# A change to a kernel

A Trainium2 kernel in Tile for eight cores. Each change is traced through the code before it is run; then its result is given, and at the end why.

## The inputs

From the reference program:

~~~python
kernel_name = 'mk_adaln_d1_jaxref_r4_f95c16'
~~~

The reference program's inputs, by name, type and shape, before any split over the cores:

~~~text
L0_attn_u: bfloat16 [1, 2048, 512]
L0_attn_in_proj_w: bfloat16 [2320, 512]
L0_attn_conv_w: bfloat16 [1280, 4]
L0_attn_conv_b: bfloat16 [1280]
L0_attn_dt_bias: bfloat16 [16]
L0_attn_A_log: bfloat16 [16]
L0_attn_D_skip: bfloat16 [16]
L0_attn_norm_w: bfloat16 [1024]
L0_attn_out_proj_w: bfloat16 [512, 1024]
L0_ffn_w_gate: bfloat16 [512, 2048]
L0_ffn_w_up: bfloat16 [512, 2048]
L0_ffn_w_down: bfloat16 [2048, 512]
L0_c: bfloat16 [1, 512]
L0_wmod: bfloat16 [512, 3072]
~~~

## The kernel

This version passes the check below.

~~~python
import numpy as np
import concourse.bass as bass
import concourse.tile as tile
from concourse import mybir
import ml_dtypes
BF = mybir.dt.bfloat16
F32 = mybir.dt.float32
AF = mybir.ActivationFunctionType
OP = mybir.AluOpType
ALL = [list(range(8))]
def input_shard_spec():
    return {"L0_wmod": (None, ("core_a", "core_b", "hbm"))}
def _consts():
    i = np.arange(128)
    ident = np.eye(128)
    neg = np.where(i[None, :] < i[:, None], -1e30, 0.0)
    q, a = i // 16, i % 16
    mk = ((a[:, None] == a[None, :]) & (q[:, None] < q[None, :])).astype(np.float64)
    id3 = np.zeros((128, 16))
    for h in range(16):
        id3[[h, 64 + h, 96 + h], h] = 1.0
    tri = (i[:, None] <= i[None, :]).astype(np.float64)
    cb = np.concatenate([ident, tri, neg, mk, id3], axis=1).astype(ml_dtypes.bfloat16)
    j8 = np.arange(8)
    aw = np.concatenate([q[None, :] < j8[:, None], j8[:, None] < j8[None, :]], axis=1).astype(np.float32)
    s3 = np.zeros((24, 8), np.float32)
    for r in range(8):
        s3[3 * r:3 * r + 3, r] = 1.0
    return cb, aw, s3
def kernel(tc, ins, outs):
    nc = tc.nc
    V, S, G, T, SP = nc.vector, nc.scalar, nc.gpsimd, nc.tensor, nc.sync
    u = ins["L0_attn_u"]
    w_in = ins["L0_attn_in_proj_w"]
    w_out = ins["L0_attn_out_proj_w"]
    out = outs[0]
    cbn, awn, s3n = _consts()
    cb_d = nc.inline_tensor(cbn, "const_bf")
    aw_d = nc.inline_tensor(awn, "const_aw")
    s3_d = nc.inline_tensor(s3n, "const_s3")
    nz_d = nc.inline_tensor(np.repeat((np.arange(8) != 0).astype(np.float32), 128).reshape(8, 128, 1), "const_nz")
    import contextlib
    es = contextlib.ExitStack()
    with es:
        cp = es.enter_context(tc.tile_pool(name="cp", bufs=1))
        ep_es = contextlib.ExitStack()
        ep = ep_es.enter_context(tc.tile_pool(name="ep", bufs=1, side="right"))
        pp = es.enter_context(tc.tile_pool(name="pp", bufs=6, space=bass.MemoryType.PSUM))
        pa = es.enter_context(tc.tile_pool(name="pa", bufs=2, space=bass.MemoryType.PSUM))
        def ps(dt=F32, n=512):
            return pp.tile([128, n], dt, tag="b", name="psb")
        def pacc():
            return pa.tile([128, 512], F32, tag="a", name="psa")
        es.enter_context(tc.manual_schedule())
        XTa = cp.tile([128, 8, 2, 128], BF, name="XTa")
        XTb = cp.tile([128, 8, 2, 128], BF, name="XTb")
        ZT = cp.tile([128, 8, 4, 128], BF, name="ZT")
        woT = cp.tile([128, 8, 512], BF, name="woT")
        mall = cp.tile([24, 384], F32, name="mall")
        dall = cp.tile([8, 16], F32, name="dall")
        Sx = cp.tile([128, 1024], BF, name="Sx")
        Pin = cp.tile([128, 1024], BF, name="Pin")
        every = cp.tile([128, 2, 8, 512], BF, name="every")
        cc = es.enter_context(tc.collective(
            replica_groups=ALL, sems=12,
            shared_outs=[t[:] for t in (XTa, XTb, ZT, woT, mall, dall, Sx, Pin, every)]))
        sem_i = [0]
        def bcast(dst, src, **pat):
            sem = cc.sems[sem_i[0]]
            sem_i[0] += 1
            inc = cc.remote_dma_broadcast_einops(dst, src, remote_sem=sem, **pat)
            cc.wait_inc(sem, inc, acquire=[dst])
        ccol = cp.tile([128, 4], BF, name="ccol")
        wm = cp.tile([128, 4, 384], BF, name="wm")
        cb = cp.tile([128, 528], BF, name="cb")
        ident, neg, mk, id3 = cb[:, 0:128], cb[:, 256:384], cb[:, 384:512], cb[:, 512:528]
        cwr = cp.tile([10, 512], BF, name="cwr")
        hv = cp.tile([128, 3, 16], BF, name="hv")
        wn = cp.tile([128, 4, 512], BF, name="wn")
        wnd = cp.tile([16, 512], BF, name="wnd")
        xm = cp.tile([128, 2, 512], BF, name="xm")
        xh = cp.tile([128, 512], BF, name="xh")
        nz = cp.tile([128, 1], F32, name="nz")
        s3 = cp.tile([24, 8], F32, name="s3")
        aw = cp.tile([8, 136], F32, name="aw")
        cbr = cp.tile([1, 1280], BF, name="cbr")
        nw = cp.tile([128, 1], BF, name="nw")
        won = cp.tile([128, 4, 128], BF, name="won")
        wg = cp.tile([128, 4, 2048], BF, name="wg")
        wu = cp.tile([128, 4, 2048], BF, name="wu")
        wd = cp.tile([128, 16, 512], BF, name="wd")
        SP.dma_start(cb[:, 0:128], cb_d[:, 0:128])
        SP.dma_start(cwr[:], ins["L0_attn_conv_w"][:, :].rearrange("(t p) k -> t (p k)", p=128))
        S.dma_start(ccol[:], ins["L0_c"][0, :].rearrange("(k p) -> p k", p=128))
        S.dma_start(wm[:], ins["L0_wmod"][:, :].rearrange("(k p) n -> p k n", p=128))
        S.preload_act_table_set("natural_log_exp_and_others")
        G.dma_start(s3[:], s3_d[:, :])
        G.dma_start(hv[:, 0, :], ins["L0_attn_dt_bias"][:].partition_broadcast(128))
        G.dma_start(hv[:, 1, :], ins["L0_attn_A_log"][:].partition_broadcast(128))
        G.dma_start(cb[:, 128:528], cb_d[:, 128:528])
        G.dma_start(hv[:, 2, :], ins["L0_attn_D_skip"][:].partition_broadcast(128))
        pid = SP.partition_id()
        V.memset(xh[:], 0.0)
        SP.dma_start(wn[:, 0, :], w_in[bass.ds(pid * 128 + 1024, 128), :])
        SP.dma_start(xm[:], u[0, bass.ds(pid * 256, 256), :].rearrange("(t p) d -> p t d", p=128))
        SP.dma_start(xh[0:3, :], u[0, bass.ds((pid * 256 + 2045) % 2048, 3), :])
        SP.dma_start(wn[:, 2:4, :], w_in[2048:2304, :].rearrange("(t p) k -> p t k", p=128))
        SP.dma_start(wnd[:], w_in[2304:2320, :])
        SP.dma_start(nz[:], nz_d[bass.ds(pid, 1), :, :].rearrange("a p o -> (a p) o"))
        SP.dma_start(wn[:, 1, :], w_in[bass.ds(pid * 128, 128), :])
        SP.dma_start(cbr[:], ins["L0_attn_conv_b"][:].unsqueeze(0))
        SP.dma_start(won[:], w_out[:, bass.ds(pid * 128, 128)].rearrange("(t p) k -> p t k", p=128))
        SP.dma_start(nw[:], ins["L0_attn_norm_w"][bass.ds(pid * 128, 128)].unsqueeze(1))
        SP.dma_start(aw[:], aw_d[:, :])
        M0 = ep.tile([128, 16, 256], BF, name="M0")
        wup = M0[:, 0:2, :].rearrange("p h l -> p (h l)")
        V.memset(wup, 0.0)
        epsc = cp.tile([128, 1], F32, name="epsc")
        V.memset(epsc[:], 1e-5)
        ones_bf = cp.tile([128, 128], BF, name="ones_bf")
        V.memset(ones_bf[:], 1.0)
        dA3 = cp.tile([128, 2, 128], F32, name="dA3")
        V.memset(dA3[:], 0.0)
        cf = ep.tile([128, 256], F32, name="cf")
        V.memset(cf[:, 128:256], 1.0)
        TRI, TRI1, ONES = cf[:, 0:256], cf[:, 0:128], cf[:, 128:256]
        pw = pacc()
        def warm(n):
            for _ in range(n):
                T.matmul(pw[:], wup[:, 0:128], wup, start=True, stop=True)
        diag = ep.tile([128, 40, 128], BF, name="diag")
        cwf = cp.tile([128, 10, 4], F32, name="cwf")
        warm(5)
        pcw = ps(BF, 1024)
        for k in range(4):
            T.transpose(pcw[:, k * 10:k * 10 + 10], cwr[:, k:512:4], ident[0:10, 0:10])
        V.tensor_copy(cwf[:].rearrange("p t k -> p k t"), pcw[:, 0:40].rearrange("p (k t) -> p k t", k=4))
        def mk_diag(i0, i1, eng=0):
            for i in range(i0, i1):
                w = cwf[:, i // 4, i % 4:i % 4 + 1]
                if eng == 0:
                    V.tensor_scalar(diag[:, i, :], ident, w, None, OP.mult)
                else:
                    S.activation(diag[:, i, :], ident, AF.Copy, scale=w)
        ce = cp.tile([128, 4], F32, name="ce")
        S.activation(ce[:], ccol[:], AF.Exp, scale=-1.0)
        mk_diag(0, 9, 1)
        V.tensor_scalar(ce[:], ce[:], 1.0, None, OP.add)
        mk_diag(32, 33)
        V.reciprocal(ce[:], ce[:])
        mk_diag(33, 34)
        scf = cp.tile([128, 4], F32, name="scf")
        sc = cp.tile([128, 4, 3], BF, name="sc")
        V.tensor_tensor(scf[:], ccol[:], ce[:], OP.mult)
        mk_diag(34, 35)
        V.tensor_copy(sc[:, :, 0], scf[:])
        mk_diag(35, 36)
        V.tensor_tensor(scf[:], scf[:], sc[:, :, 0], OP.subtract)
        mk_diag(36, 37)
        V.tensor_copy(sc[:, :, 1], scf[:])
        mk_diag(37, 38)
        V.tensor_tensor(scf[:], scf[:], sc[:, :, 1], OP.subtract)
        mk_diag(38, 39)
        V.tensor_copy(sc[:, :, 2], scf[:])
        mk_diag(39, 40)
        warm(3)
        pm_ = ps()
        for k in range(4):
            T.matmul(pm_[0:3, 0:384], sc[:, k, :], wm[:, k, :], start=(k == 0), stop=(k == 3))
        mrow = cp.tile([3, 384], F32, name="mrow")
        def w_transpose(src, m, dst, eng):
            p = ps(BF, 1024)
            for k in range(4):
                T.transpose(p[:, k * 128:k * 128 + m], src[:, k * 128:(k + 1) * 128], ident[0:m, 0:m])
            v = p[:, 0:512].rearrange("p (k m) -> p k m", k=4)[:, :, 0:m]
            if eng == 0:
                V.tensor_copy(dst, v)
            else:
                S.copy(dst, v)
        xTm = cp.tile([128, 4, 128], BF, name="xTm")
        zTm = cp.tile([128, 4, 128], BF, name="zTm")
        wTl = cp.tile([128, 4, 272], BF, name="wTl")
        S.copy(mrow[:], pm_[0:3, 0:384])
        bcast(mall[:], mrow[:], repeat="R p f -> S (R p) f")
        w_transpose(wn[:, 0, :], 128, xTm[:], 1)
        bcast(XTa[:], xTm[:, 0:2, :], repeat="R p k c -> S p R k c")
        bcast(XTb[:], xTm[:, 2:4, :], repeat="R p k c -> S p R k c")
        def rsqrt(dst, src, scale=1.0):
            S.activation(dst, src, AF.Ln, bias=epsc[:, 0:1], scale=scale)
            S.activation(dst, dst, AF.Exp, scale=-0.5)
        xs = [xm[:, 0, :], xm[:, 1, :], xh[:]]
        mv = cp.tile([128, 3, 2], F32, name="l1mv")
        rs1 = cp.tile([128, 3], F32, name="l1rs")
        st = cp.tile([128, 3, 6], F32, name="l1st")
        xns = [cp.tile([128, 512], BF, name="xn%d" % i) for i in range(3)]
        for i in range(2):
            V.bn_stats(st[:, i, :], xs[i])
            V.bn_aggr(mv[:, i, :], st[:, i, :])
        rsqrt(rs1[:, 0:2], mv[:, 0:2, 1])
        V.bn_stats(st[:, 2, :], xs[2])
        V.bn_aggr(mv[:, 2, :], st[:, 2, :])
        rsqrt(rs1[:, 2:3], mv[:, 2:3, 1])
        for i in range(3):
            V.tensor_scalar(xns[i][:], xs[i], mv[:, i, 0:1], rs1[:, i:i + 1], OP.subtract, OP.mult)
        w_transpose(wn[:, 2, :], 128, wTl[:, :, 0:128], 1)
        w_transpose(wn[:, 3, :], 128, wTl[:, :, 128:256], 0)
        w_transpose(wnd[:], 16, wTl[:, :, 256:272], 0)
        w_transpose(wn[:, 1, :], 128, zTm[:], 1)
        bcast(ZT[:], zTm[:], repeat="R p k c -> S p R k c")
        G.memset(wg[0:1, 0, 0:1], 0.0)
        SP.dma_start(wg[:], ins["L0_ffn_w_gate"][:, :].rearrange("(k p) i -> p k i", p=128))
        mk_diag(9, 13, 1)
        mk_diag(13, 16)
        negA = cp.tile([128, 16], F32, name="negA")
        S.activation(negA[:], hv[:, 1, :], AF.Exp)
        hT = ep.tile([128, 4, 260], BF, name="hT")
        mods = cp.tile([128, 24], F32, name="mods")
        modh = cp.tile([128, 8], F32, name="modh")
        ph = []
        for i in range(3):
            p = ps(BF, 1024)
            ph.append(p)
            for k in range(4):
                if i < 2:
                    T.transpose(p[:, k * 128:(k + 1) * 128], xns[i][:, k * 128:(k + 1) * 128], ident)
                else:
                    T.transpose(p[:, k * 4:k * 4 + 4], xns[i][0:4, k * 128:(k + 1) * 128], ident[0:4, 0:4])
        warm(3)
        p = ps()
        p3 = p[:, 0:24].rearrange("p (r i) -> p r i", i=3)
        for i in range(3):
            T.matmul(p3[:, :, i], mall[:, i * 128:(i + 1) * 128], s3[:], start=True, stop=True)
        warm(4)
        V.tensor_copy(mods[:], p[:, 0:24])
        sa, ca, ga = mods[:, 0:4], mods[:, 4:8], mods[:, 8:12]
        sb_, cb_, gb = mods[:, 12:16], mods[:, 16:20], mods[:, 20:24]
        V.tensor_scalar(ca, ca, 1.0, None, OP.add)
        for k in range(4):
            V.tensor_scalar(hT[:, k, 4:132], ph[0][:, k * 128:(k + 1) * 128], ca[:, k:k + 1], sa[:, k:k + 1], OP.mult, OP.add)
            S.activation(hT[:, k, 132:260], ph[1][:, k * 128:(k + 1) * 128], AF.Identity, bias=sa[:, k:k + 1], scale=ca[:, k:k + 1])
        V.tensor_scalar(modh[:], mods[:, 0:8], nz[:, 0:1], None, OP.mult)
        hh_ = hT[:, :, 1:4]
        V.tensor_tensor(hh_, ph[2][:, 0:16].rearrange("p (k c) -> p k c", c=4)[:, :, 0:3],
                        modh[:, 4:8].unsqueeze(2).to_broadcast([128, 4, 3]), OP.mult)
        V.tensor_tensor(hh_, hh_, modh[:, 0:4].unsqueeze(2).to_broadcast([128, 4, 3]), OP.add)
        pd = ps()
        for tt in range(2):
            for k in range(4):
                T.matmul(pd[:, tt * 16:tt * 16 + 16], hT[:, k, 4 + tt * 128:4 + (tt + 1) * 128],
                         wTl[:, k, 256:272], start=(k == 0), stop=(k == 3))
        dtr = cp.tile([128, 2, 16], F32, name="dtr")
        dt = cp.tile([128, 2, 16], F32, name="dt")
        tmp = cp.tile([128, 2, 16], F32, name="tmpdt")
        V.tensor_tensor(dtr[:], pd[:, 0:32].rearrange("p (t h) -> p t h", t=2),
                        hv[:, 0, :].unsqueeze(1).to_broadcast([128, 2, 16]), OP.add)
        V.scalar_tensor_tensor(tmp[:], dtr[:], -1.0, dtr[:], OP.mult, OP.min)
        S.activation(tmp[:], tmp[:], AF.Exp)
        S.activation(tmp[:], tmp[:], AF.Ln, bias=1.0)
        xbc = ep.tile([128, 10, 260], BF, name="xbc")
        def proj_xbc(t, eng):
            p = ps()
            for k in range(4):
                if t >= 8:
                    w = wTl[:, k, (t - 8) * 128:(t - 7) * 128]
                else:
                    w = (XTa, XTb)[k // 2][:, t, k % 2, :]
                T.matmul(p[:, 0:259], w, hT[:, k, 1:260], start=(k == 0), stop=(k == 3))
            if eng == 0:
                V.tensor_copy(xbc[:, t, 1:260], p[:, 0:259])
            else:
                S.copy(xbc[:, t, 1:260], p[:, 0:259])
        proj_xbc(8, 1)
        proj_xbc(9, 1)
        proj_xbc(0, 1)
        V.tensor_copy(TRI1, cb[:, 128:256])
        V.scalar_tensor_tensor(dt[:], dtr[:], 0.0, tmp[:], OP.max, OP.add)
        dA = cp.tile([128, 3, 16], F32, name="dA")
        V.scalar_tensor_tensor(dA[:, 0:2], dt[:], -1.0, negA[:].unsqueeze(1).to_broadcast([128, 2, 16]), OP.mult, OP.mult)
        V.tensor_tensor(dA[:, 2], dA[:, 0], dA[:, 1], OP.add)
        for o in (0, 64, 96):
            V.tensor_copy(dA3[:, :, o:o + 16], dA[:, 0:2])
        proj_xbc(1, 0)
        pde = ps()
        T.matmul(pde[:, 0:32], TRI1, dA[:, 0:2].rearrange("p t h -> p (t h)"), start=True, stop=True)
        T.matmul(pde[:, 16:48].rearrange("p (t h) -> p t h", t=2), ONES, dA[:, 0:3:2], start=False, stop=True, skip_group_check=True)
        pcs = ps()
        T.matmul(pcs[:, 0:256], dA3[:, 0, :], TRI, start=True, stop=True)
        T.matmul(pcs[:, 128:256], dA3[:, 1, :], TRI1, start=False, stop=True, skip_group_check=True)
        dtot = cp.tile([1, 16], F32, name="dtot")
        V.tensor_copy(dtot[:], pde[0:1, 32:48])
        bcast(dall[:], dtot[:], repeat="R p f -> S (R p) f")
        G.memset(wu[0:1, 0, 0:1], 0.0)
        SP.dma_start(wu[:], ins["L0_ffn_w_up"][:, :].rearrange("(k p) i -> p k i", p=128))
        cst = cp.tile([128, 3, 16], F32, name="cst")
        V.tensor_copy(cst[:], pde[:, 0:48].rearrange("p (t h) -> p t h", t=3))
        dec = cp.tile([128, 2, 16], F32, name="dec")
        V.tensor_tensor(dec[:], cst[:, 2:3].to_broadcast([128, 2, 16]), cst[:, 0:2], OP.subtract)
        lnd = cp.tile([128, 2, 16], F32, name="lnd")
        V.tensor_scalar(lnd[:], dt[:], 1e-30, None, OP.max)
        S.activation(dec[:], dec[:], AF.Exp)
        S.activation(lnd[:], lnd[:], AF.Ln)
        wdec = cp.tile([128, 2, 16], BF, name="wdec")
        V.tensor_tensor(wdec[:], dt[:], dec[:], OP.mult)
        V.tensor_tensor(lnd[:], lnd[:], cst[:, 0:2], OP.subtract)
        cs3 = cp.tile([128, 256], BF, name="cs3")
        r1 = cp.tile([128, 256], F32, name="r1")
        ecs = cp.tile([16, 256], BF, name="ecs")
        S.activation(ecs[:], pcs[0:16, 0:256], AF.Exp)
        V.tensor_copy(cs3[:], pcs[:, 0:256])
        V.tensor_tensor(r1[:], pcs[:, 0:256], cs3[:], OP.subtract)
        V.tensor_copy(cs3[64:128, :], r1[64:128, :])
        V.tensor_tensor(cs3[96:128, :], r1[96:128, :], cs3[96:128, :], OP.subtract)
        cbf = cp.tile([128, 2], F32, name="cbf")
        def conv_cm(t, dst):
            p = ps()
            for k in range(4):
                T.matmul(p[:, 0:256], diag[:, t * 4 + k, :], xbc[:, t, 1 + k:257 + k], start=(k == 0), stop=(k == 3))
            S.activation(dst, p[:, 0:256], AF.Silu, bias=cbf[:, t - 8:t - 7])
        def conv_tm(ts, tt, dst):
            n = len(ts) * 128
            p = ps()
            T.matmul(p[:, 0:n], ones_bf[0:1, :], cbr[:, ts[0] * 128:ts[0] * 128 + n], start=True, stop=True)
            for i, t in enumerate(ts):
                for k in range(4):
                    o = 1 + k + tt * 128
                    T.matmul(p[:, i * 128:(i + 1) * 128], xbc[:, t, o:o + 128], diag[:, t * 4 + k, :],
                             start=False, stop=True, skip_group_check=True)
            S.activation(dst, p[:, 0:n], AF.Silu)
        BT = cp.tile([128, 256], BF, name="BT")
        CT = cp.tile([128, 256], BF, name="CT")
        Bt = cp.tile([128, 2, 128], BF, name="Bt")
        X = ep.tile([128, 2, 1024], BF, name="X")
        Xw = ep.tile([128, 2, 1024], BF, name="Xw")
        XD = ep.tile([128, 2, 1024], BF, name="XD")
        def bc(a, n=64, h=16):
            return a.unsqueeze(2).to_broadcast([128, h, n])
        M1 = ep.tile([128, 16, 128], BF, name="M1")
        CBs = cp.tile([128, 384], BF, name="CBs")
        sz = ep.tile([128, 8, 256], BF, name="sz")
        sel2 = cp.tile([16, 8, 128], BF, name="sel2")
        def sel(h):
            return id3[:, h:h + 1].to_broadcast([128, 128])
        def seg0(i):
            p = ps()
            p3 = p[:].rearrange("p (h l) -> p h l", h=2)
            for j in range(2):
                T.matmul(p3[:, j, :], sel(2 * i + j), cs3[:], start=(j == 0), stop=True, skip_group_check=True)
            T.matmul(p3[:, :, 0:128], ident, neg.unsqueeze(1).to_broadcast([128, 2, 128]), start=False, stop=True, skip_group_check=True)
            for j in range(2):
                h = 2 * i + j
                S.activation(M0[:, h, :], p3[:, j, :], AF.Exp, bias=lnd[:, 0, h:h + 1])
        def mcb(b):
            hh = slice(4 * b, 4 * b + 4)
            V.tensor_tensor(M0[:, hh], M0[:, hh], CBs[:, 0:256].unsqueeze(1).to_broadcast([128, 4, 256]), OP.mult)
            V.tensor_tensor(M1[:, hh], M1[:, hh], CBs[:, 256:384].unsqueeze(1).to_broadcast([128, 4, 128]), OP.mult)
        def seg1(i):
            p = ps()
            p3 = p[:].rearrange("p (h l) -> p h l", h=4)
            for j in range(4):
                T.matmul(p3[:, j, :], sel(4 * i + j), cs3[:, 128:256], start=(j == 0), stop=True, skip_group_check=True)
            T.matmul(p3, ident, neg.unsqueeze(1).to_broadcast([128, 4, 128]), start=False, stop=True, skip_group_check=True)
            for j in range(4):
                h = 4 * i + j
                S.activation(M1[:, h, :], p3[:, j, :], AF.Exp, bias=lnd[:, 1, h:h + 1])
        Ay = cp.tile([128, 8, 256], BF, name="Ay")
        Gz = cp.tile([128, 8, 256], BF, name="Gz")
        def ydiag(b):
            p = ps()
            p3 = p[:].rearrange("p (c l) -> p c l", c=2)
            for c in range(2):
                t = 2 * b + c
                for tt in range(2):
                    T.matmul(p3[:, c, tt * 128:(tt + 1) * 128], XD[:, tt, t * 128:(t + 1) * 128], ident,
                             start=(c == 0 and tt == 0), stop=True, skip_group_check=True)
            for c in range(2):
                for e in range(2):
                    h = 4 * b + 2 * c + e
                    T.matmul(p3[e * 64:e * 64 + 64, c, :], X[:, 0, h * 64:h * 64 + 64], M0[:, h, :],
                             start=False, stop=True, skip_group_check=True)
                    T.matmul(p3[e * 64:e * 64 + 64, c, 128:256], X[:, 1, h * 64:h * 64 + 64], M1[:, h, :],
                             start=False, stop=True, skip_group_check=True)
            V.tensor_tensor(Ay[:, 2 * b:2 * b + 2, :], p3, sz[:, 2 * b:2 * b + 2, :], OP.mult)
        def gz(b):
            p = ps()
            p3 = p[:].rearrange("p (c l) -> p c l", c=2)
            for c in range(2):
                t = 2 * b + c
                T.matmul(p3[:, c, :], sel2[:, t, :], ecs[:], start=True, stop=True)
            V.tensor_tensor(Gz[:, 2 * b:2 * b + 2, :], p3, sz[:, 2 * b:2 * b + 2, :], OP.mult)
        def conv_b():
            p = ps()
            for tt in range(2):
                v = p[:, tt * 128:(tt + 1) * 128]
                T.matmul(v, ones_bf[0:1, :], cbr[:, 1024:1152], start=(tt == 0), stop=True, skip_group_check=True)
                for k in range(4):
                    o = 1 + k + tt * 128
                    T.matmul(v, xbc[:, 8, o:o + 128], diag[:, 32 + k, :], start=False, stop=True, skip_group_check=True)
            S.activation(Bt[:].rearrange("p t c -> p (t c)"), p[:, 0:256], AF.Silu)
        def conv_x(half, tt):
            xs_ = X[:, tt, half * 512:(half + 1) * 512]
            conv_tm(list(range(half * 4, half * 4 + 4)), tt, xs_)
            hs_ = slice(half * 8, half * 8 + 8)
            x3 = xs_.rearrange("p (h c) -> p h c", c=64)
            sl = slice(half * 512, (half + 1) * 512)
            V.tensor_tensor(Xw[:, tt, sl].rearrange("p (h c) -> p h c", c=64), x3, bc(wdec[:, tt, hs_], h=8), OP.mult)
            G.tensor_tensor(XD[:, tt, sl].rearrange("p (h c) -> p h c", c=64), x3, bc(hv[:, 2, hs_], h=8), OP.mult)
        def clip_gate(x, shape, nm):
            m = cp.tile(shape, F32, name=nm)
            V.scalar_tensor_tensor(m[:], x, -1.0, x, OP.mult, OP.max)
            V.tensor_scalar(m[:], m[:], 0.25, None, OP.max)
            s = cp.tile(shape, F32, name=nm + "s")
            V.tensor_scalar(s[:], x, 0.0, 2.0, OP.is_ge, OP.mult)
            V.scalar_tensor_tensor(m[:], s[:], -1.0, m[:], OP.add, OP.mult)
            return m
        proj_xbc(2, 0)
        seg1(0)
        proj_xbc(3, 0)
        seg1(1)
        mk_diag(16, 22)
        proj_xbc(4, 0)
        seg1(2)
        mk_diag(22, 27)
        proj_xbc(5, 0)
        seg1(3)
        mk_diag(27, 32)
        proj_xbc(6, 0)
        seg0(0)
        proj_xbc(7, 0)
        seg0(1)
        dm = cp.tile([8, 8, 16], F32, name="dm")
        V.tensor_tensor(dm[:], dall[:].unsqueeze(1).to_broadcast([8, 8, 16]),
                        aw[:, 128:136].unsqueeze(2).to_broadcast([8, 8, 16]), OP.mult)
        pl = ps()
        T.matmul(pl[:, 0:128], aw[:, 0:128], dm[:].rearrange("j r h -> j (r h)"), start=True, stop=True)
        coef = cp.tile([128, 8, 16], BF, name="coef")
        S.activation(coef[:], pl[:, 0:128].rearrange("p (r h) -> p r h", r=8), AF.Exp)
        Wp = ep.tile([128, 16, 8, 16], BF, name="Wp")
        G.tensor_tensor(Wp[:], coef[:].rearrange("p r h -> p h r").unsqueeze(3).to_broadcast([128, 16, 8, 16]),
                        mk.rearrange("p (r a) -> p r a", r=8).unsqueeze(1).to_broadcast([128, 16, 8, 16]), OP.mult)
        gac = clip_gate(ga, [128, 4], "gac")
        for t in range(4):
            V.tensor_scalar(won[:, t, :], won[:, t, :], gac[:, t:t + 1], None, OP.mult)
        nwf = cp.tile([128, 1], F32, name="nwf")
        V.tensor_copy(nwf[:], nw[:])
        seg0(2)
        wom = cp.tile([128, 512], BF, name="wom")
        p = ps(BF, 1024)
        for t in range(4):
            T.transpose(p[:, t * 128:(t + 1) * 128], won[:, t, :], ident)
        V.tensor_scalar(wom[:], p[:, 0:512], nwf[:, 0:1], None, OP.mult)
        bcast(woT[:], wom[:], repeat="R p f -> S p R f")
        p = ps()
        for i in range(2):
            T.matmul(p[:, i:i + 1], cbr[0:1, 1024 + i * 128:1152 + i * 128], ones_bf[0:1, 0:1], start=True, stop=True)
        V.tensor_copy(cbf[:], p[:, 0:2])
        seg0(3)
        V.tensor_scalar(cb_, cb_, 1.0, None, OP.add)
        gbc = clip_gate(gb, [128, 4], "gbc")
        gbB = cp.tile([128, 4, 128], BF, name="gbB")
        V.tensor_copy(gbB[:], gbc[:].unsqueeze(2).to_broadcast([128, 4, 128]))
        V.tensor_copy(sel2[:].rearrange("p t (a b) -> p (t a) b", a=2), ident[0:16, 0:16].unsqueeze(2).to_broadcast([16, 16, 64]))
        p = ps()
        for k in range(4):
            T.matmul(p[:, k * 128:(k + 1) * 128], gbB[:, k, :], ident, start=True, stop=True)
        gbr = cp.tile([128, 512], F32, name="gbr")
        V.tensor_copy(gbr[:], p[:])
        for i in range(4, 8):
            seg0(i)
        S.preload_act_table_set("silu_and_others")
        conv_b()
        conv_x(0, 0)
        conv_x(0, 1)
        conv_x(1, 0)
        conv_x(1, 1)
        Ssb = cp.tile([128, 1024], BF, name="Ssb")
        def zproj(b):
            p = ps()
            for t in (2 * b, 2 * b + 1):
                for k in range(4):
                    T.matmul(p[:, (t % 2) * 256:(t % 2) * 256 + 256], ZT[:, t, k, :], hT[:, k, 4:260], start=(k == 0), stop=(k == 3))
            S.activation(sz[:, 2 * b:2 * b + 2, :], p[:].rearrange("p (c l) -> p c l", c=2), AF.Silu)
        def state(half):
            p = ps()
            for tt in range(2):
                T.matmul(p[:], Bt[:, tt, :], Xw[:, tt, half * 512:(half + 1) * 512], start=(tt == 0), stop=(tt == 1))
            V.tensor_copy(Ssb[:, half * 512:(half + 1) * 512], p[:])
        conv_cm(8, BT[:])
        state(0)
        conv_cm(9, CT[:])
        state(1)
        bcast(Sx[:], Ssb[:], rearrange="R (S a) f -> S (R a) f")
        p = ps()
        T.matmul(p[:, 0:256], BT[:, 0:128], CT[:], start=True, stop=True)
        T.matmul(p[:, 256:384], BT[:, 128:256], CT[:, 128:256], start=True, stop=True)
        V.tensor_copy(CBs[:], p[:, 0:384])
        Pb = Ssb
        def prefix(half, eng):
            p = ps()
            for j in range(8):
                h = half * 8 + j
                T.matmul(p[:, j * 64:(j + 1) * 64], Wp[:, h, :, :].rearrange("p r a -> p (r a)"),
                         Sx[:, h * 64:(h + 1) * 64], start=True, stop=True, skip_group_check=True)
            o = Pb[:, half * 512:(half + 1) * 512]
            if eng == 0:
                V.tensor_copy(o, p[:])
            else:
                S.copy(o, p[:])
        zproj(0)
        mcb(0)
        zproj(1)
        gz(0)
        mcb(1)
        ydiag(0)
        prefix(0, 1)
        prefix(1, 0)
        bcast(Pin[:], Pb[:], rearrange="R (S a) f -> S (R a) f")
        G.memset(wd[0:1, 0, 0:1], 0.0)
        SP.dma_start(wd[:].rearrange("p (g j) d -> p g j d", j=4),
                     ins["L0_ffn_w_down"][:, :].rearrange("(g p j) d -> p g j d", p=128, j=4))
        zproj(2)
        zproj(3)
        S.preload_act_table_set("natural_log_exp_and_others")
        gz(1)
        ydiag(1)
        mcb(2)
        gz(2)
        ydiag(2)
        mcb(3)
        gz(3)
        ydiag(3)
        for i in range(16):
            G.tensor_tensor(wd[:, i, :], wd[:, i, :], gbr[:], OP.mult)
        y = cp.tile([128, 8, 256], BF, name="y")
        y2 = sz
        rms = cp.tile([128, 2], F32, name="rms")
        x2 = cp.tile([128, 2, 512], F32, name="x2")
        hT2 = cp.tile([128, 4, 256], BF, name="hT2")
        mv2 = cp.tile([128, 2, 2], F32, name="l2mv")
        rs2 = cp.tile([128, 2], F32, name="l2rs")
        st2 = cp.tile([128, 2, 6], F32, name="l2st")
        po = [None, None]
        def y_tile(tt):
            tk = slice(tt * 128, (tt + 1) * 128)
            for b in range(2):
                p = ps()
                p3 = p[:].rearrange("p (c l) -> p c l", c=4)
                for c in range(4):
                    t = 4 * b + c
                    T.matmul(p3[:, c, :], Pin[:, t * 128:(t + 1) * 128], CT[:, tk], start=True, stop=True)
                yb = y[:, 4 * b:4 * b + 4, tk]
                V.tensor_tensor(yb, p3, Gz[:, 4 * b:4 * b + 4, tk], OP.mult)
                V.tensor_tensor(yb, yb, Ay[:, 4 * b:4 * b + 4, tk], OP.add)
        pm = [None, None]
        def sq_tile(tt):
            tk = slice(tt * 128, (tt + 1) * 128)
            pm[tt] = ps()
            for b in range(2):
                S.activation(y2[:, 4 * b:4 * b + 4, tk], y[:, 4 * b:4 * b + 4, tk], AF.Square)
        def o_tile(tt):
            tk = slice(tt * 128, (tt + 1) * 128)
            po[tt] = ps()
            for b in range(2):
                for t in range(4 * b, 4 * b + 4):
                    T.matmul(po[tt][:], y[:, t, tk], woT[:, t, :], start=(t == 0), stop=(t == 7))
                for t in range(4 * b, 4 * b + 4):
                    T.matmul(pm[tt][:, 0:1], y2[:, t, tk], ones_bf[:, 0:1], start=(t == 0), stop=(t == 7))
            rsqrt(rms[:, tt:tt + 1], pm[tt][:, 0:1], scale=1.0 / 1024)
        def x2_tile(tt):
            V.scalar_tensor_tensor(x2[:, tt, :], po[tt][:], rms[:, tt:tt + 1], xm[:, tt, :], OP.mult, OP.add)
            V.bn_stats(st2[:, tt, :], x2[:, tt, :])
            V.bn_aggr(mv2[:, tt, :], st2[:, tt, :])
            rsqrt(rs2[:, tt:tt + 1], mv2[:, tt, 1:2])
            V.tensor_scalar(xns[tt][:], x2[:, tt, :], mv2[:, tt, 0:1], rs2[:, tt:tt + 1], OP.subtract, OP.mult)
        def h2_tile(tt):
            p = ps(BF, 1024)
            for k in range(4):
                T.transpose(p[:, k * 128:(k + 1) * 128], xns[tt][:, k * 128:(k + 1) * 128], ident)
            for k in range(4):
                d = hT2[:, k, tt * 128:(tt + 1) * 128]
                if k < 2:
                    V.tensor_scalar(d, p[:, k * 128:(k + 1) * 128], cb_[:, k:k + 1], sb_[:, k:k + 1], OP.mult, OP.add)
                else:
                    S.activation(d, p[:, k * 128:(k + 1) * 128], AF.Identity, bias=sb_[:, k:k + 1], scale=cb_[:, k:k + 1])
        y_tile(0)
        sq_tile(0)
        o_tile(0)
        y_tile(1)
        sq_tile(1)
        x2_tile(0)
        o_tile(1)
        h2_tile(0)
        ep_es.close()
        wk = es.enter_context(tc.tile_pool(name="wk", bufs=2, side="right", reuse_waits="tile"))
        lp = es.enter_context(tc.tile_pool(name="lp", bufs=1, side="right", reuse_waits="tile"))
        hs = lp.tile([128, 2, 16, 128], BF, name="hs")
        fin = lp.tile([128, 2, 512], BF, name="fin")
        fo = lp.tile([128, 2, 512], F32, name="fo")
        def gu_mm(tt, g):
            tk = slice(tt * 128, (tt + 1) * 128)
            r = []
            for w in (wg, wu):
                p = ps()
                for j in range(4):
                    c0 = g * 512 + j
                    for k in range(4):
                        T.matmul(p[:, j * 128:(j + 1) * 128], w[:, k, c0:c0 + 509:4], hT2[:, k, tk],
                                 start=(k == 0), stop=(k == 3))
                r.append(p[:].rearrange("p (j l) -> p j l", j=4))
            return r
        pair = {}
        def front(tt, g, pgu):
            i = g % 2
            if i == 0:
                pair[tt, g // 2] = tuple(wk.tile([128, 2, 4, 128], BF, name=n) for n in ("h", "sg", "ub"))
            h, sg, ub = pair[tt, g // 2]
            S.activation(sg[:, i], pgu[0], AF.Silu)
            S.copy(ub[:, i], pgu[1])
            V.tensor_tensor(h[:, i], ub[:, i], sg[:, i], OP.mult)
            S.activation(sg[:, i], h[:, i], AF.Abs)
        def back(tt, g, n):
            h, a, _ = pair[tt, g // 2]
            h, a = h[:, g % 2:g % 2 + n], a[:, g % 2:g % 2 + n]
            c1 = wk.tile([128, 2, 3, 128], BF, name="c1")[:, 0:n]
            c2 = wk.tile([128, 2, 2, 128], BF, name="c2")[:, 0:n]
            c3 = wk.tile([128, 2, 128], BF, name="c3")[:, 0:n]
            V.tensor_tensor(c1, a[:, :, 0:3], a[:, :, 1:4], OP.is_ge)
            V.tensor_tensor(c2, a[:, :, 0:2], a[:, :, 2:4], OP.is_ge)
            V.tensor_tensor(c3, a[:, :, 0], a[:, :, 3], OP.is_ge)
            w = wk.tile([128, 2, 4, 128], BF, name="w")[:, 0:n]
            V.tensor_tensor(w[:, :, 0:2], c1[:, :, 0:2], c2, OP.add)
            V.tensor_tensor(w[:, :, 2:4], c1[:, :, 1:3], c2, OP.add)
            V.tensor_tensor(w[:, :, 0:4:3], w[:, :, 0:4:3], c3.unsqueeze(2).to_broadcast([128, n, 2, 128]), OP.add)
            V.tensor_tensor(w[:, :, 1:3], w[:, :, 1:3], c1[:, :, 0:3:2], OP.subtract)
            hv_ = hs[:, tt].rearrange("p (g j) l -> p g j l", j=4)
            for j, (op, thr) in enumerate([(OP.is_ge, 2.0), (OP.is_ge, 1.0), (OP.is_le, 0.0), (OP.is_le, 1.0)]):
                V.scalar_tensor_tensor(hv_[:, g:g + n, j], w[:, :, j], thr, h[:, :, j], op, OP.mult)
        def down(tt, gs, acc, c=slice(0, 512)):
            for g in gs:
                for j in range(4):
                    i = g * 4 + j
                    T.matmul(acc[:, c], hs[:, tt, i, :], wd[:, i, c], start=(i == 0), stop=(i == 15), skip_group_check=True)
        def finish(tt, acc, c=slice(0, 512)):
            V.tensor_tensor(fin[:, tt, c], acc[:, c], x2[:, tt, c], OP.add)
            bcast(every[:, tt, :, c], fin[:, tt, c], repeat="R p f -> S p R f")
            SP.dma_start(out[0, :, c].rearrange("(r t p) d -> t p r d", r=8, p=128)[tt], every[:, tt, :, c])
        acc = [pacc(), pacc()]
        S.preload_act_table_set("silu_and_others")
        p00 = gu_mm(0, 0)
        x2_tile(1)
        p01 = gu_mm(0, 1)
        h2_tile(1)
        front(0, 0, p00)
        front(0, 1, p01)
        front(0, 2, gu_mm(0, 2))
        back(0, 0, 2)
        front(0, 3, gu_mm(0, 3))
        front(1, 0, gu_mm(1, 0))
        back(0, 2, 2)
        front(1, 1, gu_mm(1, 1))
        down(0, [0, 1], acc[0])
        front(1, 2, gu_mm(1, 2))
        back(1, 0, 2)
        down(0, [2, 3], acc[0])
        front(1, 3, gu_mm(1, 3))
        finish(0, acc[0])
        back(1, 2, 1)
        back(1, 3, 1)
        down(1, [0, 1, 2], acc[1])
        for c in (slice(0, 256), slice(256, 512)):
            down(1, [3], acc[1], c)
            finish(1, acc[1], c)
~~~

## The check

Each version is built for the chip and then run in the instruction-level simulator with its race detector on. The run must end, and the outputs must be finite and agree with the reference within bounds. A version can fail by a data race, a semaphore race, a deadlock, NaN or inf, wrong values, a read of memory that it has not written, or a refusal by the build. The simulator fills memory that was never written with NaN and refuses most reads of bytes that still belong to an earlier tile. Tile gives a tile its slot at its first write; tiles of one tag take their slots in the order in which the code first writes them, while other ready work may be reordered; a deadlock over slots is found when the kernel is built.

## Change 1, to the kernel above

~~~diff
--- before.py
+++ after.py
@@ -124,8 +124,8 @@
         cf = ep.tile([128, 256], F32, name="cf")
         V.memset(cf[:, 128:256], 1.0)
         TRI, TRI1, ONES = cf[:, 0:256], cf[:, 0:128], cf[:, 128:256]
-        pw = pacc()
         def warm(n):
+            pw = pacc()
             for _ in range(n):
                 T.matmul(pw[:], wup[:, 0:128], wup, start=True, stop=True)
         diag = ep.tile([128, 40, 128], BF, name="diag")
@@ -225,7 +225,7 @@
                     T.transpose(p[:, k * 128:(k + 1) * 128], xns[i][:, k * 128:(k + 1) * 128], ident)
                 else:
                     T.transpose(p[:, k * 4:k * 4 + 4], xns[i][0:4, k * 128:(k + 1) * 128], ident[0:4, 0:4])
-        warm(3)
+        warm(2)
         p = ps()
         p3 = p[:, 0:24].rearrange("p (r i) -> p r i", i=3)
         for i in range(3):
@@ -311,21 +311,17 @@
         V.tensor_copy(cs3[64:128, :], r1[64:128, :])
         V.tensor_tensor(cs3[96:128, :], r1[96:128, :], cs3[96:128, :], OP.subtract)
         cbf = cp.tile([128, 2], F32, name="cbf")
-        def conv_cm(t, dst):
-            p = ps()
-            for k in range(4):
-                T.matmul(p[:, 0:256], diag[:, t * 4 + k, :], xbc[:, t, 1 + k:257 + k], start=(k == 0), stop=(k == 3))
-            S.activation(dst, p[:, 0:256], AF.Silu, bias=cbf[:, t - 8:t - 7])
-        def conv_tm(ts, tt, dst):
+        def conv_cm(t, v):
+            for k in range(4):
+                T.matmul(v, diag[:, t * 4 + k, :], xbc[:, t, 1 + k:257 + k], start=(k == 0), stop=True, skip_group_check=True)
+        def conv_tm(ts, tt, p):
             n = len(ts) * 128
-            p = ps()
             T.matmul(p[:, 0:n], ones_bf[0:1, :], cbr[:, ts[0] * 128:ts[0] * 128 + n], start=True, stop=True)
             for i, t in enumerate(ts):
                 for k in range(4):
                     o = 1 + k + tt * 128
                     T.matmul(p[:, i * 128:(i + 1) * 128], xbc[:, t, o:o + 128], diag[:, t * 4 + k, :],
                              start=False, stop=True, skip_group_check=True)
-            S.activation(dst, p[:, 0:n], AF.Silu)
         BT = cp.tile([128, 256], BF, name="BT")
         CT = cp.tile([128, 256], BF, name="CT")
         Bt = cp.tile([128, 2, 128], BF, name="Bt")
@@ -387,18 +383,12 @@
                 t = 2 * b + c
                 T.matmul(p3[:, c, :], sel2[:, t, :], ecs[:], start=True, stop=True)
             V.tensor_tensor(Gz[:, 2 * b:2 * b + 2, :], p3, sz[:, 2 * b:2 * b + 2, :], OP.mult)
-        def conv_b():
-            p = ps()
-            for tt in range(2):
-                v = p[:, tt * 128:(tt + 1) * 128]
-                T.matmul(v, ones_bf[0:1, :], cbr[:, 1024:1152], start=(tt == 0), stop=True, skip_group_check=True)
-                for k in range(4):
-                    o = 1 + k + tt * 128
-                    T.matmul(v, xbc[:, 8, o:o + 128], diag[:, 32 + k, :], start=False, stop=True, skip_group_check=True)
-            S.activation(Bt[:].rearrange("p t c -> p (t c)"), p[:, 0:256], AF.Silu)
-        def conv_x(half, tt):
+        def x_mm(half, tt, p):
+            conv_tm(list(range(half * 4, half * 4 + 4)), tt, p)
+            return p
+        def x_out(half, tt, p):
             xs_ = X[:, tt, half * 512:(half + 1) * 512]
-            conv_tm(list(range(half * 4, half * 4 + 4)), tt, xs_)
+            S.activation(xs_, p[:], AF.Silu)
             hs_ = slice(half * 8, half * 8 + 8)
             x3 = xs_.rearrange("p (h c) -> p h c", c=64)
             sl = slice(half * 512, (half + 1) * 512)
@@ -413,19 +403,19 @@
             V.scalar_tensor_tensor(m[:], s[:], -1.0, m[:], OP.add, OP.mult)
             return m
         proj_xbc(2, 0)
+        proj_xbc(3, 0)
+        proj_xbc(4, 0)
         seg1(0)
-        proj_xbc(3, 0)
+        proj_xbc(5, 0)
         seg1(1)
         mk_diag(16, 22)
-        proj_xbc(4, 0)
+        proj_xbc(6, 0)
         seg1(2)
         mk_diag(22, 27)
-        proj_xbc(5, 0)
+        proj_xbc(7, 0)
         seg1(3)
         mk_diag(27, 32)
-        proj_xbc(6, 0)
         seg0(0)
-        proj_xbc(7, 0)
         seg0(1)
         dm = cp.tile([8, 8, 16], F32, name="dm")
         V.tensor_tensor(dm[:], dall[:].unsqueeze(1).to_broadcast([8, 8, 16]),
@@ -443,6 +433,7 @@
         nwf = cp.tile([128, 1], F32, name="nwf")
         V.tensor_copy(nwf[:], nw[:])
         seg0(2)
+        x00 = x_mm(0, 0, pacc())
         wom = cp.tile([128, 512], BF, name="wom")
         p = ps(BF, 1024)
         for t in range(4):
@@ -454,6 +445,7 @@
             T.matmul(p[:, i:i + 1], cbr[0:1, 1024 + i * 128:1152 + i * 128], ones_bf[0:1, 0:1], start=True, stop=True)
         V.tensor_copy(cbf[:], p[:, 0:2])
         seg0(3)
+        x01 = x_mm(0, 1, pacc())
         V.tensor_scalar(cb_, cb_, 1.0, None, OP.add)
         gbc = clip_gate(gb, [128, 4], "gbc")
         gbB = cp.tile([128, 4, 128], BF, name="gbB")
@@ -464,14 +456,34 @@
             T.matmul(p[:, k * 128:(k + 1) * 128], gbB[:, k, :], ident, start=True, stop=True)
         gbr = cp.tile([128, 512], F32, name="gbr")
         V.tensor_copy(gbr[:], p[:])
-        for i in range(4, 8):
-            seg0(i)
+        seg0(4)
+        pb = ps()
+        for tt in range(2):
+            v = pb[:, tt * 128:(tt + 1) * 128]
+            T.matmul(v, ones_bf[0:1, :], cbr[:, 1024:1152], start=(tt == 0), stop=True, skip_group_check=True)
+            for k in range(4):
+                o = 1 + k + tt * 128
+                T.matmul(v, xbc[:, 8, o:o + 128], diag[:, 32 + k, :], start=False, stop=True, skip_group_check=True)
+        conv_cm(8, pb[:, 256:512])
+        seg0(5)
+        pc = ps()
+        conv_cm(9, pc[:, 0:256])
+        x10 = x_mm(1, 0, ps())
+        seg0(6)
+        seg0(7)
         S.preload_act_table_set("silu_and_others")
-        conv_b()
-        conv_x(0, 0)
-        conv_x(0, 1)
-        conv_x(1, 0)
-        conv_x(1, 1)
+        S.activation(BT[:], pb[:, 256:512], AF.Silu, bias=cbf[:, 0:1])
+        S.activation(CT[:], pc[:, 0:256], AF.Silu, bias=cbf[:, 1:2])
+        S.activation(Bt[:].rearrange("p t c -> p (t c)"), pb[:, 0:256], AF.Silu)
+        x11 = x_mm(1, 1, ps())
+        x_out(0, 0, x00)
+        x_out(0, 1, x01)
+        p = ps()
+        T.matmul(p[:, 0:256], BT[:, 0:128], CT[:], start=True, stop=True)
+        T.matmul(p[:, 256:384], BT[:, 128:256], CT[:, 128:256], start=True, stop=True)
+        x_out(1, 0, x10)
+        V.tensor_copy(CBs[:], p[:, 0:384])
+        x_out(1, 1, x11)
         Ssb = cp.tile([128, 1024], BF, name="Ssb")
         def zproj(b):
             p = ps()
@@ -483,16 +495,12 @@
             p = ps()
             for tt in range(2):
                 T.matmul(p[:], Bt[:, tt, :], Xw[:, tt, half * 512:(half + 1) * 512], start=(tt == 0), stop=(tt == 1))
-            V.tensor_copy(Ssb[:, half * 512:(half + 1) * 512], p[:])
-        conv_cm(8, BT[:])
+            S.copy(Ssb[:, half * 512:(half + 1) * 512], p[:])
         state(0)
-        conv_cm(9, CT[:])
+        mcb(0)
+        zproj(0)
         state(1)
         bcast(Sx[:], Ssb[:], rearrange="R (S a) f -> S (R a) f")
-        p = ps()
-        T.matmul(p[:, 0:256], BT[:, 0:128], CT[:], start=True, stop=True)
-        T.matmul(p[:, 256:384], BT[:, 128:256], CT[:, 128:256], start=True, stop=True)
-        V.tensor_copy(CBs[:], p[:, 0:384])
         Pb = Ssb
         def prefix(half, eng):
             p = ps()
@@ -505,27 +513,25 @@
                 V.tensor_copy(o, p[:])
             else:
                 S.copy(o, p[:])
-        zproj(0)
-        mcb(0)
+        mcb(1)
         zproj(1)
         gz(0)
-        mcb(1)
+        zproj(2)
         ydiag(0)
+        mcb(2)
+        zproj(3)
         prefix(0, 1)
-        prefix(1, 0)
+        gz(1)
+        prefix(1, 1)
         bcast(Pin[:], Pb[:], rearrange="R (S a) f -> S (R a) f")
         G.memset(wd[0:1, 0, 0:1], 0.0)
         SP.dma_start(wd[:].rearrange("p (g j) d -> p g j d", j=4),
                      ins["L0_ffn_w_down"][:, :].rearrange("(g p j) d -> p g j d", p=128, j=4))
-        zproj(2)
-        zproj(3)
         S.preload_act_table_set("natural_log_exp_and_others")
-        gz(1)
         ydiag(1)
-        mcb(2)
+        mcb(3)
         gz(2)
         ydiag(2)
-        mcb(3)
         gz(3)
         ydiag(3)
         for i in range(16):
@@ -559,17 +565,21 @@
         def o_tile(tt):
             tk = slice(tt * 128, (tt + 1) * 128)
             po[tt] = ps()
-            for b in range(2):
-                for t in range(4 * b, 4 * b + 4):
+            def om(ts):
+                for t in ts:
                     T.matmul(po[tt][:], y[:, t, tk], woT[:, t, :], start=(t == 0), stop=(t == 7))
-                for t in range(4 * b, 4 * b + 4):
-                    T.matmul(pm[tt][:, 0:1], y2[:, t, tk], ones_bf[:, 0:1], start=(t == 0), stop=(t == 7))
+            om(range(6))
+            for t in range(8):
+                T.matmul(pm[tt][:, 0:1], y2[:, t, tk], ones_bf[:, 0:1], start=(t == 0), stop=(t == 7))
+            om(range(6, 8))
             rsqrt(rms[:, tt:tt + 1], pm[tt][:, 0:1], scale=1.0 / 1024)
-        def x2_tile(tt):
+        def x2_stt(tt):
             V.scalar_tensor_tensor(x2[:, tt, :], po[tt][:], rms[:, tt:tt + 1], xm[:, tt, :], OP.mult, OP.add)
+        def x2_stat(tt):
             V.bn_stats(st2[:, tt, :], x2[:, tt, :])
             V.bn_aggr(mv2[:, tt, :], st2[:, tt, :])
             rsqrt(rs2[:, tt:tt + 1], mv2[:, tt, 1:2])
+        def x2_norm(tt):
             V.tensor_scalar(xns[tt][:], x2[:, tt, :], mv2[:, tt, 0:1], rs2[:, tt:tt + 1], OP.subtract, OP.mult)
         def h2_tile(tt):
             p = ps(BF, 1024)
@@ -583,14 +593,20 @@
                     S.activation(d, p[:, k * 128:(k + 1) * 128], AF.Identity, bias=sb_[:, k:k + 1], scale=cb_[:, k:k + 1])
         y_tile(0)
         sq_tile(0)
+        y_tile(1)
         o_tile(0)
-        y_tile(1)
         sq_tile(1)
-        x2_tile(0)
+        x2_stt(0)
+        x2_stat(0)
         o_tile(1)
+        x2_stt(1)
+        x2_norm(0)
+        warm(4)
         h2_tile(0)
+        x2_stat(1)
+        x2_norm(1)
         ep_es.close()
-        wk = es.enter_context(tc.tile_pool(name="wk", bufs=2, side="right", reuse_waits="tile"))
+        wk = es.enter_context(tc.tile_pool(name="wk", bufs=3, side="right", reuse_waits="tile"))
         lp = es.enter_context(tc.tile_pool(name="lp", bufs=1, side="right", reuse_waits="tile"))
         hs = lp.tile([128, 2, 16, 128], BF, name="hs")
         fin = lp.tile([128, 2, 512], BF, name="fin")
@@ -607,33 +623,30 @@
                                  start=(k == 0), stop=(k == 3))
                 r.append(p[:].rearrange("p (j l) -> p j l", j=4))
             return r
-        pair = {}
+        unit = {}
         def front(tt, g, pgu):
-            i = g % 2
-            if i == 0:
-                pair[tt, g // 2] = tuple(wk.tile([128, 2, 4, 128], BF, name=n) for n in ("h", "sg", "ub"))
-            h, sg, ub = pair[tt, g // 2]
-            S.activation(sg[:, i], pgu[0], AF.Silu)
-            S.copy(ub[:, i], pgu[1])
-            V.tensor_tensor(h[:, i], ub[:, i], sg[:, i], OP.mult)
-            S.activation(sg[:, i], h[:, i], AF.Abs)
-        def back(tt, g, n):
-            h, a, _ = pair[tt, g // 2]
-            h, a = h[:, g % 2:g % 2 + n], a[:, g % 2:g % 2 + n]
-            c1 = wk.tile([128, 2, 3, 128], BF, name="c1")[:, 0:n]
-            c2 = wk.tile([128, 2, 2, 128], BF, name="c2")[:, 0:n]
-            c3 = wk.tile([128, 2, 128], BF, name="c3")[:, 0:n]
-            V.tensor_tensor(c1, a[:, :, 0:3], a[:, :, 1:4], OP.is_ge)
-            V.tensor_tensor(c2, a[:, :, 0:2], a[:, :, 2:4], OP.is_ge)
-            V.tensor_tensor(c3, a[:, :, 0], a[:, :, 3], OP.is_ge)
-            w = wk.tile([128, 2, 4, 128], BF, name="w")[:, 0:n]
-            V.tensor_tensor(w[:, :, 0:2], c1[:, :, 0:2], c2, OP.add)
-            V.tensor_tensor(w[:, :, 2:4], c1[:, :, 1:3], c2, OP.add)
-            V.tensor_tensor(w[:, :, 0:4:3], w[:, :, 0:4:3], c3.unsqueeze(2).to_broadcast([128, n, 2, 128]), OP.add)
-            V.tensor_tensor(w[:, :, 1:3], w[:, :, 1:3], c1[:, :, 0:3:2], OP.subtract)
-            hv_ = hs[:, tt].rearrange("p (g j) l -> p g j l", j=4)
+            u_ = unit[tt, g] = tuple(wk.tile([128, 4, 128], BF, name=n) for n in ("h", "sg", "ub"))
+            S.activation(u_[1][:], pgu[0], AF.Silu)
+            S.copy(u_[2][:], pgu[1])
+        def mid(tt, g):
+            h, sg, ub = unit[tt, g]
+            V.tensor_tensor(h[:], ub[:], sg[:], OP.mult)
+            S.activation(sg[:], h[:], AF.Abs)
+        def back(tt, g):
+            h, a, _ = unit[tt, g]
+            c1 = wk.tile([128, 3, 128], BF, name="c1")
+            c2 = wk.tile([128, 2, 128], BF, name="c2")
+            c3 = wk.tile([128, 128], BF, name="c3")
+            w = wk.tile([128, 4, 128], BF, name="w")
+            V.tensor_tensor(c1[:], a[:, 0:3], a[:, 1:4], OP.is_ge)
+            V.tensor_tensor(c2[:], a[:, 0:2], a[:, 2:4], OP.is_ge)
+            V.tensor_tensor(c3[:], a[:, 0], a[:, 3], OP.is_ge)
+            V.tensor_tensor(w[:, 0:2], c1[:, 0:2], c2[:], OP.add)
+            V.tensor_tensor(w[:, 2:4], c1[:, 1:3], c2[:], OP.add)
+            V.tensor_tensor(w[:, 0:4:3], w[:, 0:4:3], c3[:].unsqueeze(1).to_broadcast([128, 2, 128]), OP.add)
+            V.tensor_tensor(w[:, 1:3], w[:, 1:3], c1[:, 0:3:2], OP.subtract)
             for j, (op, thr) in enumerate([(OP.is_ge, 2.0), (OP.is_ge, 1.0), (OP.is_le, 0.0), (OP.is_le, 1.0)]):
-                V.scalar_tensor_tensor(hv_[:, g:g + n, j], w[:, :, j], thr, h[:, :, j], op, OP.mult)
+                V.scalar_tensor_tensor(hs[:, tt, g * 4 + j], w[:, j], thr, h[:, j], op, OP.mult)
         def down(tt, gs, acc, c=slice(0, 512)):
             for g in gs:
                 for j in range(4):
@@ -644,27 +657,27 @@
             bcast(every[:, tt, :, c], fin[:, tt, c], repeat="R p f -> S p R f")
             SP.dma_start(out[0, :, c].rearrange("(r t p) d -> t p r d", r=8, p=128)[tt], every[:, tt, :, c])
         acc = [pacc(), pacc()]
+        q = {}
+        q[0, 0] = gu_mm(0, 0)
+        q[0, 1] = gu_mm(0, 1)
+        h2_tile(1)
         S.preload_act_table_set("silu_and_others")
-        p00 = gu_mm(0, 0)
-        x2_tile(1)
-        p01 = gu_mm(0, 1)
-        h2_tile(1)
-        front(0, 0, p00)
-        front(0, 1, p01)
-        front(0, 2, gu_mm(0, 2))
-        back(0, 0, 2)
-        front(0, 3, gu_mm(0, 3))
-        front(1, 0, gu_mm(1, 0))
-        back(0, 2, 2)
-        front(1, 1, gu_mm(1, 1))
-        down(0, [0, 1], acc[0])
-        front(1, 2, gu_mm(1, 2))
-        back(1, 0, 2)
-        down(0, [2, 3], acc[0])
-        front(1, 3, gu_mm(1, 3))
+        front(0, 0, q[0, 0])
+        mid(0, 0)
+        order = [(t, g) for t in range(2) for g in range(4)]
+        plan = {(1, 1): (0, [0, 1]), (1, 2): (0, [2])}
+        for i in range(1, 8):
+            k = order[i]
+            if k not in q:
+                q[k] = gu_mm(*k)
+            if k in plan:
+                down(plan[k][0], plan[k][1], acc[0])
+            front(*k, q[k])
+            mid(*k)
+            back(*order[i - 1])
+        down(0, [3], acc[0])
         finish(0, acc[0])
-        back(1, 2, 1)
-        back(1, 3, 1)
+        back(1, 3)
         down(1, [0, 1, 2], acc[1])
         for c in (slice(0, 256), slice(256, 512)):
             down(1, [3], acc[1], c)
~~~

### Trace

1. The diff, hunk by hunk:
 - `pw = pacc()` moves into `warm`: PSUM tag "a", 2 slots, a new tile per call.
 - `warm(3)` becomes `warm(2)`.
 - `conv_cm` and `conv_tm` take a PSUM target and lose their ACT evacuation.
 - `conv_b`/`conv_x` become inline code, `x_mm` and `x_out`.
 - `proj_xbc` calls move earlier among the `seg1`/`seg0` calls.
 - `x00`, `x01` use tag "a"; `pb`, `pc`, `x10`, `x11` use tag "b" (6 slots).
 - `state` evacuates on ACT; `mcb`, `zproj`, `gz`, `ydiag`, `prefix` and the table preload are reordered.
 - `o_tile` reorders its matmuls; `x2_tile` splits in three; a late `warm(4)` appears before `ep_es.close()`.
 - `wk` gets 3 buffers; `front`/`mid`/`back` work on one group; the tail becomes a loop.

2. Tag "a". First writes in code order: warm(5) slot 0, warm(3) slot 1, warm(2) slot 0, warm(4) slot 1, `x00` slot 0, `x01` slot 1, late warm slot 0, `acc[0]` slot 1, `acc[1]` slot 0. Can a taker wait on something behind itself? The late warm needs `x00` read, which is `S.activation(xs_, p[:], AF.Silu)` in `x_out(0, 0)`, much earlier. `acc[0]` needs `x01` read, also earlier. `acc[1]` needs only the late warm's matmuls finished. No cycle.

3. Late `warm(4)` reads `wup`, a view of `M0[:, 0:2, :]`. The zeros are long gone: `seg0(0)` wrote heads 0 and 1 over all 256 columns, and `mcb(0)` multiplied them. All bytes are written and belong to the same tile `M0`. Values are an exponential masked with -1e30 (giving 0) times CB, so they are finite, and the product in PSUM is read by nobody. `M0` lives in `ep`, which closes after this call. The `wk`/`lp` tiles that reuse its bytes carry `reuse_waits="tile"`, and these matmuls, which read `wup`, count as accessors of `M0`. Closed.

4. `pb` holds three regions in one bank. The bias matmul at tt=0 has start=True and clears the bank's bits; tt=1 begins with start=False on clear bits and overwrites, then adds. Next `conv_cm(8, pb[:, 256:512])` starts with start=True at k=0. Does this spoil columns 0:256? The Trainium skill's PSUM page says the first-matmul flag clears bits over the bank and leaves data; what breaks is a later accumulate into the earlier group. Columns 0:256 get none: all ten of their matmuls precede it, and matmuls go in program order. Columns 256:512 overwrite at k=0 and add at k=1..3. Sound.

5. Sources of the moved convolutions. `x_mm(0, ·)` needs `xbc` 0..3 and `diag` 0..15: made by `mk_diag(0, 9, 1)`, `(9, 13, 1)`, `(13, 16)`. `x_mm(1, ·)` needs `diag` 16..31, made by `(16, 22)`, `(22, 27)`, `(27, 32)` before `seg0(0)`, and `xbc` 4..7, all projected before `seg1(3)`. Tiles 8 and 9 use `diag` 32..39, made at the start. `cbf` is copied after `x00` is issued but before BT and CT use it as bias: `cbf[:, 0:1]` for 8 and `cbf[:, 1:2]` for 9 match the old `t - 8:t - 7`.

6. Tag "b" around these, in order of first write: pb, seg0(5), pc, x10, seg0(6), seg0(7), x11. Even if x11 had to wait for the slot of `pb`, the BT and Bt activations stand before `x_mm(1, 1, ps())` and need no matmul behind it. Then come the CB product, state(0) (`pc` read by CT), zproj(0) (`x10` read by `x_out(1, 0)`), state(1), zproj(1), gz(0) (`x11` read by `x_out(1, 1)`). Every release precedes its taker in code.

7. Middle reorder. CBs is copied before `mcb(0)`. `ydiag(0)` needs mcb(0) and zproj(0); `gz(1)` and `ydiag(1)` need zproj(1), mcb(1); `ydiag(2)` needs zproj(2), mcb(2); `ydiag(3)` needs zproj(3), mcb(3): all are earlier. All Silu calls finish before the switch back to natural log. Could `prefix` overwrite Ssb while the first broadcast reads it? `Pb = Ssb` is the same tracked tile: the prefix writes carry a dependency on that transfer, and `prefix` also needs `Sx`. The two halves now written by ACT are tracked likewise. Broadcast count: mall, XTa, XTb, ZT, dall, woT, Sx, Pin and three in `finish`, 11 of 12 semaphores, unchanged order.

8. `o_tile`: om t=0..5, eight matmuls into `pm`, om t=6,7. `po` and `pm` are separate tiles, hence separate banks, so the open `po` group keeps its bits. `rsqrt` of `pm` follows. `y_tile(1)` now first-writes its two tiles before `po[0]` and `pm[0]`, although `pm[0]` was named earlier; slots go by first write, so naming does no harm. `x2_stt(1)` before `x2_norm(0)` writes another plane of `x2`. `sz` (as `y2`) has its last read in `o_tile(1)`, before the close.

9. Tail tiles, tag "b", in order of first write: po1, pm1, h2(0), q00's two, q01's two, h2(1), q02's two. Six first writes before q01's second tile is po1, read by `x2_stt(1)`; before h2(1) it is pm1, read by `rsqrt`; before q02's second it is q00's first, read by `front(0, 0)`. At i=3, six first writes before q03's two tiles are q00's second and q01's first, read by `front` of (0,0) and of (0,1) at i=1. No wait points forward. `h2_tile(1)` precedes the first tt=1 product at i=4.

10. Loop: i=1 runs back(0,0), i=4 back(0,3), i=7 back(1,2). `down(0, [0, 1])` at i=5 has backs from i=1,2; `[2]` at i=6 has i=3; `[3]` follows the loop. `back(1, 3)` comes before `down(1, [3])`, and groups 0..2 were done at i=5..7. The start flag falls on i == 0 and stop on i == 15 as before.

11. `wk`: with 3 buffers unit i reuses unit i-3, whose `back` ran at step i-2. Bytes: h, sg, ub 3×1024×3 = 9216; c1, c2, c3, w 2560×3 = 7680; total 16896 against 22528 before. Shapes: `w[:, 0:4:3]` is [128, 2, 128], matching the broadcast c3; `c1[:, 0:3:2]` matches `w[:, 1:3]`; `hs[:, tt, g * 4 + j]` is the old `hv_[:, g, j]`. The ranking arithmetic is unchanged.

12. Weighing: no step leads to a failure. The riskiest new access is the late `warm` read of `M0`, closed by its position before `ep_es.close()` and by the tile-level reuse waits; next is the shared bank `pb`, closed by the completed first regions. The forecast is a pass.

Verdict before the run: it passes the check (chance of passing: 88 in 100).

### Result

The version passed the check.

## Why change 1 passed

A near version deadlocked:

~~~text
concourse.bass_interp.DeadlockException: Deadlock detected!
Tile psa_597 (needed by I-598, InstMatmult from kernel.py::319) is waiting for a slot of tag 'a' of pool 'pa' (bufs=2); all of that tag's slots are held by psa_172, psa_560.
If the tiles on a line above must be live at the same time, raise bufs= for their tag or give some of them another tag.
Core 0, ins I-599, InstMatmult from kernel.py::323 deadlocked waiting for instruction I-598, InstMatmult from kernel.py::319 to start in instruction I-599
Core 0, ins I-600, InstMatmult from kernel.py::323 deadlocked waiting for instruction I-598, InstMatmult from kernel.py::319 to start in instruction I-600
[cut]
~~~

From that version to this one:

~~~diff
--- before.py
+++ after.py
@@ -125,6 +125,6 @@
         V.memset(cf[:, 128:256], 1.0)
         TRI, TRI1, ONES = cf[:, 0:256], cf[:, 0:128], cf[:, 128:256]
-        pw = pacc()
         def warm(n):
+            pw = pacc()
             for _ in range(n):
                 T.matmul(pw[:], wup[:, 0:128], wup, start=True, stop=True)
~~~

The tightest place is tag "a" of pool "pa", with two slots. `x00 = x_mm(0, 0, pacc())` and `x01 = x_mm(0, 1, pacc())` are live together until `x_out(0, 0, x00)` and `x_out(0, 1, x01)`, so both slots must be free. `pw = pacc()` inside `warm` gives each call its own tile, which ends with that call's matmuls, so the four early calls are finished when `x00` and `x01` are first written.

The near version made one `pw` outside `warm`. The late `warm(4)`, after `x2_norm(0)`, kept that tile live past the `x_mm` calls that make `x00` and `x01`. The message says psa_597 waits while psa_172 and psa_560 hold all slots of tag 'a'. By the hunk header of the first diff, line 319 is the bias matmul of `conv_tm`, so psa_597 is an `x_mm` tile of this tag. It is `x01`, because `x00` would have found only one other holder, `pw`; the two holders are therefore `pw` and `x00`.

Neither holder can end. The late `warm(4)` is TensorE work written behind `x01`. `x_out(0, 0, x00)` stands behind the ScalarE reads of `pb` and `pc`, whose matmuls also follow `x01` in the code.

The rule, from the statement of the check and the message: a tile takes its slot at its first write, and at most bufs=2 tiles of the tag are live at once. The deadlock gives no program, so nothing reaches a chip.

The trace in hindsight. Step 2 decided it: it lists the tag "a" tiles in first-write order with one tile per `warm` call, and finds that no taker waits on something behind itself. It does not say what a single long-lived `pw` would have done. Recounted and right: 10 matmuls in columns 0:256 of `pb`, 11 of 12 semaphores, and 16896 against 22528 bytes for `wk`. Step 7's protection of `Ssb` as a broadcast source rests on Tile's tracking, which no printed line shows; the pass settles it in the simulator only.

To carry over. When a change lets new tiles share a small PSUM tag, or adds a late use of an old tile of that tag, list every tile from first write to last use and check that the live ones never exceed bufs. A scratch tile created once and used again late holds its slot throughout.
